# A change to a kernel

A Trainium2 kernel in raw Bass. Each change is traced through the code before it is run; then its result is given, and at the end why.

## The inputs

The reference program's inputs, by name, type and shape:

~~~text
x: float32 [2, 2048, 512]
ctx_2048: float32 [2, 154, 1024]
L0_attn_Wqkv: float32 [512, 1536]
L0_attn_bqkv: float32 [1536]
L0_attn_Wproj: float32 [512, 512]
L0_attn_bproj: float32 [512]
L0_attn_mapping: int32 [2048]
L0_xattn_Wq: float32 [512, 1024]
L0_xattn_Wkv: float32 [1024, 2048]
L0_xattn_null_kv: float32 [2, 64]
L0_xattn_Wout: float32 [1024, 512]
L0_xattn_ln_scale: float32 [512]
L0_xattn_ln_bias: float32 [512]
L0_ffn_Wr: float32 [512, 8]
L0_ffn_br: float32 [8]
L0_ffn_W1: float32 [8, 512, 512]
L0_ffn_b1: float32 [8, 512]
L0_ffn_W2: float32 [8, 512, 512]
L0_ffn_b2: float32 [8, 512]
~~~

## The kernel

This version passes the check below. Parts that the changes do not touch are left out, as marked.

~~~python
import concourse.bass as bass
from concourse import mybir
from concourse.alu_op_type import AluOpType as ALU
from contextlib import ExitStack
F32 = mybir.dt.float32
F32R = mybir.dt.float32r
I32 = mybir.dt.int32
ACT = mybir.ActivationFunctionType
AX = mybir.AxisListType
P = 128
B, M, D = 2, 2048, 512
T = B * M
NT = T // P
G = 4
NG = NT // G
KD = D // P
# ... lines 17 to 21 left out
EPS1 = 1e-5
# ... lines 23 to 33 left out
BURSTS = ((0, 3), (3, 6), (6, 8))
NS = len(BURSTS)
# ... lines 36 to 40 left out
def need(eng, sem, value):
    if not isinstance(value, int) or value > 0:
        eng.wait_ge(sem, value)
# ... lines 44 to 54 left out
def decoder_kernel(nc, x, ctx, wqkv, bqkv, wproj, bproj, mapping, wq2, wkv2, null_kv, wout, ln_scale, ln_bias,
                   wr, br, w1, b1, w2, b2, out):
# ... lines 57 to 64 left out
    with ExitStack() as keep:
# ... lines 66 to 114 left out
        with nc.Block() as block:
# ... lines 116 to 140 left out
            with ExitStack() as st:
                cross_attention(nc, block, sem, lambda *a: sb(*a, stack=st), tail, banks, x1_tiles, out_tiles, slots_dram, slot_tiles,
                                w1, w2, ident, upper, ones, minus_half, rev, token_int, token_f, lns_b, lnb_b,
                                br_b, wr_sb, k2, v2_main, v2_rest, early, big_h, big_l, tiles, turned_h, turned_l, wide, rows)
        release_sems()
        with ExitStack() as st:
            experts(nc, sem, lambda *a: sb(*a, stack=st), bank, slot_tiles, out_rows, w1, b1, w2, b2, ident,
                    big_h, big_l, tiles, turned_h, turned_l, wide, rows)
def setup(nc, block, sem, sb, bank, x_rows, ctx, wqkv, bqkv, wproj, bproj, mapping, wkv2, null_kv, ln_scale, ln_bias, wr, br,
# ... lines 150 to 220 left out
    def _(sp):
# ... lines 222 to 258 left out
        with nc.allow_non_contiguous_dma(reason="32 bytes of a row"):
# ... lines 260 to 316 left out
    def _(act):
# ... lines 318 to 343 left out
        for n in range(NC):
            split(n + 1)
            for c in range(HB if n < KB else 3):
                act.wait_ge(kv_done, m + 1)
                src = bank[2 + m % 3]
                if n < KB:
                    main, rest = (0, P) if c == 0 else (REM + 1, 0)
                    act.activation(k2[:, :, HB * n + c, main:main + P],
                                   src[:, 0:2 * P].rearrange("p (b k) -> p b k", b=B), ACT.Copy, scale=SCALE2)
                    act.activation(k2[:, :, HB * n + c, rest:rest + REM],
                                   src[:, 2 * P:2 * P + 64].rearrange("p (b k) -> p b k", b=B)[:, :, 0:REM],
                                   ACT.Copy, scale=SCALE2).then_inc(kv_evac, 1)
# ... lines 356 to 367 left out
        for c, place in ((0, LC), (1, REM)):
            act.activation(k2[:, :, c::2, place:place + 1],
                           null_k[:, 0:1].rearrange("p (a b c) -> p a b c", a=1, b=1)
                           .to_broadcast([P, B, KI // 2, 1]), ACT.Copy, scale=SCALE2)
# ... lines 372 to 389 left out
    def _(dve):
# ... lines 391 to 416 left out
        def norm(b):
# ... lines 418 to 426 left out
            dve.tensor_scalar(var_eps[:, :], mv[:, :, 1], EPS1, None, ALU.add).then_inc(xk_eps, 1)
# ... lines 428 to 590 left out
def self_attention(nc, block, sem, retire, sb, late, banks, x_rows, x_tiles, x1_tiles, ident, head_mask, minus_half, bproj_b, wq_h, wq_l,
# ... lines 592 to 606 left out
    top = sb("a_top", [P, 2, 2 * KD])
# ... lines 608 to 612 left out
    names = ("stats_done aggr_done eps_done rstd_done normed "
             "x_turned x_high x_low q_done q_evac k_ready v_ready s_done s_top s_shifted s_exp a_done sum_done "
# ... lines 615 to 626 left out
    def there(i):
        return 0 <= i < NG
    def tiled(n):
        return 0 <= n < NT
# ... lines 631 to 641 left out
    def _(sp):
# ... lines 643 to 674 left out
        for t in range(G):
            sp.wait_ge(x1_stored[t], 16 * NG)
    @block.gpsimd
    def _(pool):
        def segment(n, j):
            return pool.value_load(seg_tab[0:1, bass.ds(2 * n + j, 1)], min_val=0, max_val=B * NSEG - 1)
        def values(n):
            hold(pool, s["a_done"], n - 1)
            for j in range(2):
                g = segment(n, j)
                ins = pool.tensor_copy(v_seg[:, 2 * (n % 2) + j:2 * (n % 2) + j + 1, :], v1[:, bass.ds(g, 1), :])
            ins.then_inc(s["v_ready"], 1)
        def keys(n):
            hold(pool, s["s_done"], n - 1)
# ... lines 689 to 704 left out
        def step(i, t, n):
            if tiled(n + 1) and n >= 0:
                values(n + 1)
            if tiled(n + 2) and n >= 0:
                keys(n + 2)
            if t and i < NG:
# ... lines 711 to 735 left out
        values(0)
        pool.wait_ge(late["biases_loaded"], 16 * 6)
        for i in range(NG):
# ... lines 739 to 743 left out
    def _(act):
        def expo(n):
            act.wait_ge(s["s_shifted"], n + 1)
            act.activation(prob[:, n % 2, :], prob[:, n % 2, :], ACT.Exp, scale=SCALE1).then_inc(s["s_exp"], 1)
        def q_copy(i, c):
            act.wait_ge(s["q_done"], KD * i + c + 1)
            if i == NG:
# ... lines 751 to 782 left out
        def step(i, t, n):
            if t == 0:
                xt_copy(i + 1, 0)
                xt_copy(i + 1, 1)
                if tiled(n):
                    expo(n)
                xt_copy(i + 1, 2)
                xt_copy(i + 1, 3)
            elif i + 1 < NG:
# ... lines 792 to 795 left out
            if t == 3:
                q_copy(i + 1, 5 if i + 1 == NG else 3)
            if t in (1, 2) and tiled(n):
                expo(n + 1)
            if tiled(n):
                recip_copy(n)
            if t == 0 and tiled(n):
                expo(n + 1)
# ... lines 804 to 832 left out
        for i in range(NG):
# ... lines 834 to 837 left out
        q_copy(NG, 6)
        wo_split(1)
        first_expo(1)
        q_copy(NG, 7)
# ... lines 842 to 844 left out
    def _(dve):
        def row_stats(m):
# ... lines 847 to 855 left out
            dve.tensor_scalar(var_eps[:, k:k + 1], mv[:, k, 1:2], EPS1, None, ALU.add).then_inc(s["eps_done"], 1)
# ... lines 857 to 861 left out
        def shift(n):
            s3 = s_banks.rearrange("p h (j q) -> p h j q", q=BLK)
            dve.wait_ge(s["s_done"], n + 1)
            dve.tensor_reduce(top[:, n % 2, :].rearrange("p (h j) -> p h j", j=2), s3, AX.X, ALU.max)\
                .then_inc(s["s_top"], 1)
            dve.wait_ge(s["s_top"], n + 1)
            dve.tensor_tensor(prob[:, n % 2, :].rearrange("p (h j q) -> p h j q", j=2, q=BLK), s3,
                              top[:, n % 2, :].rearrange("p (h j q) -> p h j q", j=2, q=1)
# ... lines 870 to 1005 left out
        for i in range(NG):
# ... lines 1007 to 1010 left out
        dve.wait_ge(s["q_done"], KD * NG)
# ... lines 1012 to 1021 left out
    def _(pe):
# ... lines 1023 to 1029 left out
        def queries(i, c):
            pe.wait_ge(s["x_low"], G * (i + 1))
            need(pe, s["q_evac"], KD * i + c - 1)
            if i == NG:
                pe.wait_ge(s["w_low"], len(SPLIT_AT))
            for k in range(KD):
                last = product(pe, q_bank[c % 2][:, :],
                               [a[:, k, c * P:(c + 1) * P] for a in ((big_h, big_l) if i == NG else (wq_h, wq_l))],
                               [a[:, k, :] for a in (xt_h, xt_l)], k == 0, k == KD - 1)
            last.then_inc(s["q_done"], 1)
        def scores(n, mixed_before):
            i, t = n // G, n % G
            pe.wait_ge(s["q_evac"], KD * (i + 1))
            hold(pe, s["k_ready"], n + 1)
            hold(pe, s["s_shifted"], n)
            hold(pe, s["a_norm"], mixed_before)
            for j in range(2):
                for c in range(KD):
                    for h in range(4):
                        heads, keys = slice(32 * h, 32 * h + 32), slice(32 * c, 32 * c + 32)
                        last = pe.matmul(s_banks[keys, h, BLK * j:BLK * (j + 1)],
                                         k_seg[heads, 2 * (n % 2) + j, c, :],
                                         qt[heads, i % 2, c, t * P + BLK * j:t * P + BLK * (j + 1)],
                                         start=True, stop=True)
            last.then_inc(s["s_done"], 1)
# ... lines 1055 to 1067 left out
        def values(n, shifted_before):
            hold(pe, s["v_ready"], n + 1)
            hold(pe, s["s_exp"], n + 1)
            hold(pe, s["a_norm"], n)
            hold(pe, s["s_shifted"], shifted_before)
            for j in range(2):
                for h in range(4):
                    for c in range(KD):
                        heads, keys = slice(32 * h, 32 * h + 32), slice(32 * c, 32 * c + 32)
                        o = h * P + BLK * j
                        last = pe.matmul(a_banks[heads, c, BLK * j:BLK * (j + 1)],
                                         v_seg[keys, 2 * (n % 2) + j, heads], prob[keys, n % 2, o:o + BLK],
                                         start=True, stop=True)
            last.then_inc(s["a_done"], 1)
# ... lines 1082 to 1088 left out
        def first_scores(b):
# ... lines 1090 to 1094 left out
            pe.wait_ge(s["q_evac"], KD * NG + end)
# ... lines 1096 to 1101 left out
        def first(i, n):
# ... lines 1103 to 1109 left out
            if tiled(n):
                scores(n + 1, n)
            turn_x(i + 1, 3)
            if tiled(n):
                spread_recip(n)
                values(n, n + 2)
            queries(i + 1, 0)
        def middle(i, t, n):
            if tiled(n):
                sums(n)
                scores(n + 1, n)
                project(n - 1)
                spread_recip(n)
                values(n, n + 2)
            if i + 1 < NG:
# ... lines 1125 to 1128 left out
        def last(i, n):
            if tiled(n):
                sums(n)
            queries(i + 1, 5 if i + 1 == NG else 3)
            if tiled(n):
                spread_recip(n)
                values(n, n + 1)
                project(n - 1)
            if tiled(n + 1):
                scores(n + 1, n + 1)
# ... lines 1139 to 1168 left out
        scores(0, 0)
        for i in range(NG):
# ... lines 1171 to 1176 left out
        queries(NG, 6)
        first_scores(1)
        queries(NG, 7)
# ... lines 1180 to 1182 left out
def cross_attention(nc, block, sem, sb, late, banks, x1_tiles, out_tiles, slots_dram, slot_tiles, w1, w2, ident, upper,
# ... lines 1184 to 1202 left out
    before = sb("b_before", [P, G + 1, E])
# ... lines 1204 to 1206 left out
    names = ("padded wr_summed wr_negated x_loaded0 x_loaded1 x_loaded2 x_loaded3 x_normed x_turned "
             "x_high x_low q_done q_evac s_done s_max s_exp s_recip s_scaled pt_turned pt_evac pt_evac_act o_done "
             "ot_high ot_low w_done w_evac w_centred xr_biased x2_made y_turned y_evac l_done l_evac l_ready "
             "route_step route_exp counted counts_read routed scattered scatter_issued expert_high expert_low first_normed "
# ... lines 1211 to 1214 left out
    first_rows = [sem(f"b_first_rows{k}") for k in range(G)]
    expert_loaded = [sem("b_expert_loaded0"), sem("b_expert_loaded1")]
    ln = {k: {n: sem(f"b_{k}_{n}") for n in ("stats", "aggr", "eps", "rstd")} for k in kinds}
    s_banks, pt_bank, w_bank, q_bank, xy_bank = banks[:, 0:2, :], *(banks[:, k, :] for k in (2, 3, 4, 5))
    ot_bank = (banks[:, 6, :], banks[:, 7, :])
    NB = NG // B
    HERE = {0: 0, 1: 1, 2: 4, 3: 6}
    BATCHES = [(G * g, G) for g in range(NG - 1)] + [(NT - G, G - 1), (NT - 1, 1)]
    BASE = [sum(20 + c for _, c in BATCHES[:r]) for r in range(len(BATCHES))]
    TOPS, CHOSEN, READY = 2, 6, 13
    SENT = [16 * sum(c for _, c in BATCHES[:r]) for r in range(len(BATCHES) + 1)]
    LAST = len(BATCHES) - 1
    new_raw = qt[:, 0, :, :].rearrange("p c t -> p (c t)").rearrange("p (a n) -> p a n", a=2)
    new_h, new_l = (a[:, :, :].rearrange("p k n -> p (k n)").rearrange("p (m n) -> p m n", m=2) for a in (wq_h, wq_l))
    def run(step):
        for i in range(NG + 1):
            for t in range(G):
                step(i, t, G * i + t)
    def there(i):
        return 0 <= i < NG
    def tiled(n):
        return 0 <= n < NT
    def deferred(i, t):
        return t == 3 and there(i + 1)
    first_banks = [banks[:, k, :] for k in (0, 1, 3, 4)]
    def wo_part(a, u):
        return a[:, 2 * u:2 * u + 2, :]
    def row(n):
        return rows[:, n // G % 2, n % G, 0:D]
    @block.sync
    def _(sp):
        def load_rows(i):
            need(sp, s["scattered"], SENT[max(i - 1, 0)])
            for m in range(G * i, G * (i + 1)):
# ... lines 1249 to 1254 stand in the diff
            if t == 0 and there(i + 2):
# ... lines 1256 to 1266 stand in the diff
        run(step)
        for k in range(2 * G):
            sp.wait_ge(x2_stored[k], 16 * NT // (2 * G))
        sp.wait_ge(s["scattered"], SENT[LAST + 1])
        for k in range(G):
            sp.dma_start(rows[:, 0, k, :], slot_tiles[:, k, :]).then_inc(first_rows[k], 16)
    @block.gpsimd
    def _(pool):
        def power(kind, count):
            hold(pool, ln[kind]["eps"], count)
            k = (count - 1) % G if kind == "y" else 0
            pool.tensor_tensor(rstd[kind][:, k:k + 1], var_eps[kind][:, :], minus_half[:, 0:1], ALU.pow)\
                .then_inc(ln[kind]["rstd"], 1)
        def scatter(r):
            first, c = BATCHES[r]
            hold(pool, s["routed"], r + 1)
            for m in range(first, first + c):
                pool.indirect_dma_start(out=slots_dram, out_offset=bass.IndirectOffsetOnAxis(
                    ap=slot_idx[:, m % G:m % G + 1], axis=0), in_=rows[:, m // G % 2, m % G, :], in_offset=None)\
                    .then_inc(s["scattered"], 16)
        def step(i, t, n):
            if t == 3 and 0 < i < NG:
                scatter(i - 1)
            if t == 1 and there(i + 2):
                power("x", n)
            if n == NT - 1:
                power("y", n - 1)
                power("w", n)
            elif tiled(n - 2):
                power("y", n - 1)
            if n == NT + 1:
                scatter(LAST - 1)
                scatter(LAST)
                pool.sem_inc(s["scatter_issued"], 1)
            if tiled(n):
                hold(pool, xr_loaded[n % (2 * G)], 16 * (n // (2 * G) + 1))
                pool.tensor_tensor(row(n), row(n), lnb_b[:, :], ALU.add).then_inc(s["xr_biased"], 1)
# ... lines 1304 to 1311 left out
    def _(act):
        def expo(n, b):
            need(act, s["s_max"], NS * (n - 1) + b + 1)
            for j in range(*BURSTS[b]):
                for h in range(2):
                    o = (j - BURSTS[b][0]) * L2
                    last = act.activation(prob[:, n % 2, j, h:h + 2 * L2 - 1:2], s_banks[:, h, o:o + L2], ACT.Exp,
                                          bias=neg_top[:, n % 2, h, j:j + 1],
                                          accum_out=total[:, n % 2, h, j:j + 1])
            last.then_inc(s["s_exp"], 1)
# ... lines 1322 to 1324 left out
        def pt_copy(n, u):
            if u == 0:
                need(act, s["o_done"], n)
            need(act, s["pt_turned"], 5 * n + u + 1)
            act.activation(pt[:, 4 * u:4 * u + 4, :], pt_bank.rearrange("p (c t) -> p c t", c=4), ACT.Copy)\
                .then_inc(s["pt_evac_act"], 1)
# ... lines 1331 to 1335 left out
        def ot_copy(n, u):
            need(act, s["o_done"], n + 1)
            if u == 1:
                need(act, s["w_done"], n)
            act.activation(ot_h[:, 4 * u:4 * u + 4, :], ot_bank[u].rearrange("p (c t) -> p c t", c=4),
                           ACT.Copy).then_inc(s["ot_high"], 1)
        def w_copy(n):
            need(act, s["w_done"], n + 1)
            need(act, s["x2_made"], n)
            act.activation(ws[:, :], w_bank, ACT.Copy).then_inc(s["w_evac"], 1)
        def route_exp(r):
            need(act, s["route_step"], BASE[r] + TOPS)
            k = slice(BATCHES[r][0] % G, BATCHES[r][0] % G + BATCHES[r][1])
            act.activation(p_e[:, k, :], q_e[:, k, :], ACT.Exp).then_inc(s["route_exp"], 1)
        def turned_y(n):
            need(act, s["y_turned"], n + 1)
            act.activation(yt[:, :, :], xy_bank.rearrange("p (c t) -> p c t", c=KD), ACT.Copy)\
                .then_inc(s["y_evac"], 1)
        def wo_split(u):
            act.wait_ge(late["wo_loaded"][u], 16)
            act.activation(wo_part(wo_h, u), wo_part(late["wo_raw"], u), ACT.Copy).then_inc(late["wo_high"], 1)
        def opening():
            xt_copy(1, 0)
            xt_copy(1, 1)
            pt_copy(0, 0)
            xt_copy(1, 2)
            xt_copy(1, 3)
            act.wait_ge(s["padded"], 1)
            expo(1, 0)
            pt_copy(0, 2)
            wo_split(3)
            q_copy(1, 0)
            pt_copy(0, 3)
            expo(1, 1)
            q_copy(1, 1)
            expo(1, 2)
            ot_copy(0, 0)
            ot_copy(0, 1)
            q_copy(1, 2)
        def expert_split(k):
            m, cols = k // 4, slice(k % 4 * 512, k % 4 * 512 + 512)
# ... lines 1377 to 1386 stand in the diff
                route_exp(LAST - 1)
                w_copy(n - 1)
                turned_y(n - 1)
                route_exp(LAST)
                for k in range(G):
                    need(act, s["first_turned"], k + 1)
                    act.activation(xt_h[:, :, k * P:(k + 1) * P],
                                   first_banks[k].rearrange("p (k t) -> p k t", k=KD), ACT.Copy)\
                        .then_inc(s["first_high"], 1)
            if n >= NT:
                return
            if tiled(n):
                pt_copy(n, 0)
            if n == NT - 1:
                expert_split(6)
            if t == 2 and there(i - 1):
                route_exp(i - 1)
            if turning:
                xt_copy(i + 1, 0)
                xt_copy(i + 1, 1)
            if tiled(n + 1):
                expo(n + 1, 0)
            if tiled(n):
                pt_copy(n, 2)
            if turning:
                xt_copy(i + 1, 2)
            if tiled(n):
                pt_copy(n, 3)
            if turning:
# ... lines 1416 to 1423 stand in the diff
                q_copy(i + 1, 1)
            if not deferred(i, t) and tiled(n - 1):
                w_copy(n - 1)
            if t == 3 and querying:
                q_copy(i + 1, 7)
            if tiled(n - 2):
                turned_y(n - 2)
            if n == NT - 1:
# ... lines 1432 to 1439 stand in the diff
                ot_copy(n, 0)
            if deferred(i, t) and tiled(n - 1):
                w_copy(n - 1)
            if tiled(n):
                ot_copy(n, 1)
            if t in (1, 2) and querying:
                q_copy(i + 1, 2 * t + 1)
        run(step)
    @block.vector
    def _(dve):
        dve.memset(before[:, :, :], 0.0)
        def norm_stats(kind, count, src, eps):
            dve.bn_stats(stats[kind][:, :], src).then_inc(ln[kind]["stats"], 1)
            hold(dve, ln[kind]["stats"], count)
            both = mean_var(count - 1) if kind == "y" else mv[kind][:, :]
            dve.bn_aggr(both, stats[kind][:, :]).then_inc(ln[kind]["aggr"], 1)
            need(dve, ln[kind]["aggr"], count)
            dve.tensor_scalar(var_eps[kind][:, :], both[:, 1:2], eps, None, ALU.add)\
                .then_inc(ln[kind]["eps"], 1)
        def mean_var(n):
            return rows[:, n // G % 2, n % G, D + 2:D + 4]
        def top(n, b):
            first, end = BURSTS[b]
            need(dve, s["s_done"], NS * (n - 1) + b + 1)
            dve.tensor_reduce(neg_top[:, n % 2, :, first:end],
                              s_banks[:, :, 0:(end - first) * L2].rearrange("p h (j k) -> p h j k", k=L2), AX.X,
                              ALU.max, negate=True).then_inc(s["s_max"], 1)
        def scale(n, b):
            first, end = BURSTS[b]
            need(dve, s["s_exp"], NS * (n - 1) + b + 1)
            heads = recip[:, n % 2, :, first:end]
            dve.reciprocal(heads, total[:, n % 2, :, first:end]).then_inc(s["s_recip"], 1)
            need(dve, s["s_recip"], NS * (n - 1) + b + 1)
            p = prob[:, n % 2, first:end, 0:2 * L2].rearrange("p j (k h) -> p j k h", h=2)
            dve.tensor_tensor(p, p, heads.rearrange("p h (j k) -> p j k h", k=1)
                              .to_broadcast([P, end - first, L2, 2]), ALU.mult).then_inc(s["s_scaled"], 1)
        def pt_copy(n, u):
            need(dve, s["pt_turned"], 5 * n + u + 1)
            dve.tensor_copy(pt[:, 4 * u:4 * u + 4, :], pt_bank.rearrange("p (c t) -> p c t", c=4))\
                .then_inc(s["pt_evac"], 1)
# ... lines 1480 to 1485 left out
        def ot_copy(n, u):
            need(dve, s["ot_high"], 2 * n + u + 1)
            dve.tensor_tensor(ot_l[:, 4 * u:4 * u + 4, :], ot_bank[u].rearrange("p (c t) -> p c t", c=4),
                              ot_h[:, 4 * u:4 * u + 4, :].bitcast(F32), ALU.subtract).then_inc(s["ot_low"], 1)
        def w_stats(n):
            need(dve, s["w_evac"], n + 1)
            norm_stats("w", n + 1, ws[:, :], EPS2)
            dve.scalar_tensor_tensor(ws[:, :], ws[:, :], mv["w"][:, 0:1], lns_b[:, :], ALU.subtract, ALU.mult)\
                .then_inc(s["w_centred"], 1)
        def x_stats(i, k):
            need(dve, s[f"x_loaded{k}"], 16 * (i + 1))
            norm_stats("x", G * i + k + 1, xn[:, k, :], EPS1)
# ... lines 1498 to 1501 left out
        def add_residual(n):
            need(dve, s["w_centred"], n + 1)
            need(dve, ln["w"]["rstd"], n + 1)
            need(dve, s["xr_biased"], n + 1)
            dve.scalar_tensor_tensor(row(n), ws[:, :], rstd["w"][:, :], row(n), ALU.mult, ALU.add)\
                .then_inc(s["x2_made"], 1)
        def logits(n):
            need(dve, s["l_done"], n + 1)
            dve.scalar_tensor_tensor(logit[:, n % G, :], neg_wr[:, :], mean_var(n)[:, 0:1], xy_bank[:, 0:E],
                                     ALU.mult, ALU.add).then_inc(s["l_evac"], 1)
            need(dve, s["l_evac"], n + 1)
            need(dve, ln["y"]["rstd"], n + 1)
            dve.scalar_tensor_tensor(logit[:, n % G, :], logit[:, n % G, :], rstd["y"][:, n % G:n % G + 1],
                                     br_b[:, :], ALU.mult, ALU.add).then_inc(s["l_ready"], 1)
        def router(first, steps):
            for k, op in enumerate(steps):
# ... lines 1518 to 1526 left out
        def route_tops(r):
            c, k, _, _ = places(r)
            lg, top4, rank4 = logit[:, k, :], c4["top4"][:, k], c4["rank4"][:, k]
            need(dve, s["l_ready"], BATCHES[r][0] + c)
            router(BASE[r], [
                lambda: dve.tensor_reduce(top4, lg, AX.X, ALU.max),
                lambda: dve.tensor_tensor(q_e[:, k, :], lg, by8(top4, c), ALU.subtract),
                lambda: dve.tensor_tensor(r_e[:, k, :], lg, by8(top4, c), ALU.is_ge),
                lambda: dve.tensor_tensor(r_e[:, k, :], r_e[:, k, :], rev_by(c), ALU.mult),
                lambda: dve.tensor_reduce(rank4, r_e[:, k, :], AX.X, ALU.max),
                lambda: dve.tensor_tensor(onehot[:, k, :], rev_by(c), by8(rank4, c), ALU.is_equal),
            ])
        def route_gates(r):
            c, k, m, here = places(r)
            gate, slot, spare = c4["gate4"][:, k], c4["slot4"][:, k], token_f[:, m]
            def put(col):
                return here[:, k, col:col + 1].rearrange("p t a -> p (t a)")
            need(dve, s["route_exp"], r + 1)
            need(dve, ln["y"]["rstd"], BATCHES[r][0] + c)
            router(BASE[r] + CHOSEN, [
                lambda: dve.tensor_reduce(c4["sum4"][:, k], p_e[:, k, :], AX.X, ALU.add),
                lambda: dve.reciprocal(gate, c4["sum4"][:, k]),
                lambda: dve.tensor_tensor(put(D + 3), rstd["y"][:, k], gate, ALU.mult),
                lambda: dve.tensor_copy(put(D), gate),
                lambda: dve.tensor_scalar(put(D + 1).bitcast(I32), token_int[:, m], 0, None, ALU.add),
                lambda: dve.tensor_scalar(slot, c4["rank4"][:, k], -float(CAP), float(CAP * E - T), ALU.mult,
                                          ALU.add),
                lambda: dve.tensor_tensor(slot, slot, spare, ALU.subtract),
            ])
        def read_counts(r):
            need(dve, s["counted"], r + 1)
            need(dve, s["l_done"], BATCHES[r][0] + G + 1)
            dve.tensor_copy(counts[:, :, :, :].rearrange("p a t e -> p (a t e)"),
                            xy_bank[:, 64:64 + 2 * G * E]).then_inc(s["counts_read"], 1)
# ... lines 1561 to 1583 left out
        def first_scale():
            first, end = BURSTS[NS - 1]
            dve.wait_ge(late["e_exp"], NS)
            heads = recip[:, 0, :, first:end]
            dve.reciprocal(heads, total[:, 0, :, first:end]).then_inc(late["e_recip"], 1)
            dve.wait_ge(late["e_recip"], NS)
            p = prob[:, 0, first:end, 0:2 * L2].rearrange("p j (k h) -> p j k h", h=2)
            dve.tensor_tensor(p, p, heads.rearrange("p h (j k) -> p j k h", k=1)
                              .to_broadcast([P, end - first, L2, 2]), ALU.mult).then_inc(late["e_scaled"], 1)
        def wo_split(u):
            dve.wait_ge(late["wo_high"], u + 1)
            dve.tensor_tensor(wo_part(wo_l, u), wo_part(late["wo_raw"], u), wo_part(wo_h, u).bitcast(F32),
                              ALU.subtract).then_inc(late["wo_low"], 1)
        def opening():
            dve.memset(prob[:, 1, :, 2 * L2:PAIR], 0.0).then_inc(s["padded"], 1)
            xt_copy(1, 0)
            xt_copy(1, 1)
            first_scale()
            top(1, 0)
            xt_copy(1, 2)
            pt_copy(0, 1)
            xt_copy(1, 3)
            wo_split(2)
            scale(1, 0)
            wo_split(3)
            top(1, 1)
            pt_copy(0, 4)
            scale(1, 1)
            top(1, 2)
            scale(1, 2)
            ot_copy(0, 0)
            ot_copy(0, 1)
            dve.wait_ge(s["wr_summed"], 1)
            dve.tensor_scalar(neg_wr[:, :], w_bank[:, 0:E], -1.0, None, ALU.mult).then_inc(s["wr_negated"], 1)
        def expert_split(k):
            m, cols = k // 4, slice(k % 4 * 512, k % 4 * 512 + 512)
# ... lines 1620 to 1629 stand in the diff
                norm_stats("y", n - 1, row(n - 2), EPS1)
                logits(n - 2)
                route_tops(LAST - 1)
                route_gates(LAST - 1)
                w_stats(n - 1)
                add_residual(n - 1)
                need(dve, s["x2_made"], n)
                norm_stats("y", n, row(n - 1), EPS1)
                route_slots(LAST - 1)
                logits(n - 1)
                route_tops(LAST)
                route_gates(LAST)
                route_slots(LAST)
                need(dve, s["scatter_issued"], 1)
                for k in range(4, 8):
                    expert_split(k)
                for k in range(G):
                    dve.wait_ge(first_rows[k], 16)
                    dve.tensor_scalar(xn[:, k, :], rows[:, 0, k, 0:D], rows[:, 0, k, D + 2:D + 3],
                                      rows[:, 0, k, D + 3:D + 4], ALU.subtract, ALU.mult)\
                        .then_inc(s["first_normed"], 1)
                for k in range(G):
                    need(dve, s["first_high"], k + 1)
                    dve.tensor_tensor(xt_l[:, :, k * P:(k + 1) * P],
                                      first_banks[k].rearrange("p (k t) -> p k t", k=KD),
                                      xt_h[:, :, k * P:(k + 1) * P].bitcast(F32), ALU.subtract)\
                        .then_inc(s["first_low"], 1)
                need(dve, s["first_low"], G)
            if n >= NT:
                return
            if turning:
# ... lines 1661 to 1668 stand in the diff
                pt_copy(n, 1)
            if t == 1 and there(i + 2):
                x_stats(i, 0)
            if t == 2 and there(i - 1):
                route_gates(i - 1)
            if t == 3 and there(i - 1):
                route_slots(i - 1)
            if tiled(n + 1):
# ... lines 1677 to 1683 stand in the diff
                norm_stats("y", n - 1, row(n - 2), EPS1)
            if t == 1 and there(i + 2):
                x_norm(i, 0)
            if turning:
# ... lines 1688 to 1695 stand in the diff
                w_stats(n - 1)
            if t and there(i + 2):
                x_stats(i, t)
            if tiled(n + 1):
                if t == 0:
                    top(n + 1, 2)
                    scale(n + 1, 1)
                else:
                    scale(n + 1, 1)
                    top(n + 1, 2)
            if not deferred(i, t) and n != NT - 1 and tiled(n - 1):
                add_residual(n - 1)
            if t and there(i + 2):
                x_norm(i, t)
            if tiled(n + 1):
                scale(n + 1, 2)
            if tiled(n):
                ot_copy(n, 0)
            if n == NT - 1:
                add_residual(n - 1)
            if not deferred(i, t) and tiled(n):
                ot_copy(n, 1)
            if t == 2 and there(i - 1):
                read_counts(i - 1)
            if tiled(n - 2):
                logits(n - 2)
            if deferred(i, t) and tiled(n - 1):
                w_stats(n - 1)
            if deferred(i, t) and tiled(n):
                ot_copy(n, 1)
            if t == 1 and there(i - 1):
                route_tops(i - 1)
        run(step)
    @block.tensor
    def _(pe):
        def turn_p(n, u):
            if u == 0:
                need(pe, s["s_scaled"], NS * n)
            evac, value = ((s["pt_evac"], 2 * n), (s["pt_evac_act"], 3 * n + 1), (s["pt_evac"], 2 * n + 1),
                           (s["pt_evac_act"], 3 * n + 2), (s["pt_evac_act"], 3 * n + 3))[u]
            need(pe, evac, value)
            for k in range(4):
                if u == 0:
                    o = 2 * PAIR * k + 2 * P
                    src = flat[:, n % 2, o:o + P]
                else:
                    o = 2 * PAIR * (u - 1) + (k if k < 2 else PAIR + 2 * (REM + 1) + k - 2)
                    src = flat[:, n % 2, o:o + 2 * P - 1:2]
                last = pe.transpose(pt_bank[:, k * P:(k + 1) * P], src, ident[:, :])
            last.then_inc(s["pt_turned"], 1)
        def scores(n, b):
            first, end = BURSTS[b]
            need(pe, s["s_exp"], NS * (n - 1) + b)
            if n % G == 0:
                need(pe, s["q_evac"], KI * (n // G - 1) + end)
            for j in range(first, end):
                for h in range(2):
                    rows_h, o = slice(D2 * h, D2 * h + D2), (j - first) * L2
                    last = pe.matmul(s_banks[:, h, o:o + L2],
                                     qt[rows_h, n // G % 2, j, n % G * P:(n % G + 1) * P],
                                     k2[rows_h, n // (G * NB), j, :], start=True, stop=True)
            last.then_inc(s["s_done"], 1)
        def values(n):
# ... lines 1759 to 1785 left out
        def output(n, first, end):
            need(pe, s["ot_low"], 2 * n + first // 4 + 1)
            if first == 0:
                need(pe, s["w_evac"], n)
                if n == 0:
                    pe.wait_ge(s["wr_negated"], 1)
                    pe.wait_ge(late["wo_low"], 4)
            for c in range(first, end):
                w = 2 * (c % 4) + c // 4
                last = product(pe, w_bank, [a[:, c, :] for a in (ot_h, ot_l)],
                               [a[:, w, :] for a in (wo_h, wo_l)], c == 0, c == KI - 1)
            if end == KI:
                last.then_inc(s["w_done"], 1)
# ... lines 1799 to 1809 left out
        def turn_y(n):
            need(pe, s["x2_made"], n + 1)
            need(pe, s["l_evac"], n)
            need(pe, s["counts_read"], min((n - 1) // G, LAST - 1))
            need(pe, s["x_low"], min(G * ((n + 2) // G + 1), NT - G))
            for k in range(KD):
                last = pe.transpose(xy_bank[:, k * P:(k + 1) * P], row(n)[:, k * P:(k + 1) * P], ident[:, :])
            last.then_inc(s["y_turned"], 1)
        def count(r):
            first, c = BATCHES[r]
            if r < LAST - 1:
                bank = xy_bank
                need(pe, s["y_evac"], first + G + 1)
            else:
                bank = pt_bank
                need(pe, s["pt_evac"], 2 * NT)
                need(pe, s["route_step"], BASE[r - 1] + READY + BATCHES[r - 1][1] + 1)
            need(pe, s["route_step"], BASE[r] + CHOSEN)
            oh = onehot[:, first % G:first % G + c, :].rearrange("p t e -> p (t e)")
            pe.matmul(bank[:, 64:64 + c * E], upper[:, :], oh, start=True, stop=True)
            pe.matmul(bank[:, 64 + c * E:64 + 2 * c * E], ones[:, :], oh, start=True, stop=True)\
                .then_inc(s["counted"], 1)
        def logits(n):
            need(pe, s["y_evac"], n + 1)
            for k in range(KD):
                last = pe.matmul(xy_bank[:, 0:E], yt[:, k, :], wr_sb[:, k, :], start=k == 0, stop=k == KD - 1)
            last.then_inc(s["l_done"], 1)
        def step(i, t, n):
            if n == NT:
                output(n - 1, 0, 3)
                turn_y(n - 2)
                output(n - 1, 3, 4)
                output(n - 1, 4, 6)
                logits(n - 2)
                output(n - 1, 6, 8)
                count(LAST - 1)
                turn_y(n - 1)
                logits(n - 1)
                count(LAST)
                need(pe, s["s_exp"], NS * (NT - 1))
                need(pe, s["w_evac"], NT)
                need(pe, s["q_evac"], KI * (NG - 1))
                for k in range(G):
                    need(pe, s["first_normed"], k + 1)
                    for c in range(KD):
                        last = pe.transpose(first_banks[k][:, c * P:(c + 1) * P], xn[:, k, c * P:(c + 1) * P],
                                            ident[:, :])
                    last.then_inc(s["first_turned"], 1)
            if n >= NT:
                return
# ... lines 1860 to 1865 stand in the diff
                scores(n + 1, 0)
            if now:
                turn_p(n, 0)
            if turning:
                turn_x(i + 1, 0)
            if past:
                output(n - 1, 0, 2)
            if now:
                turn_p(n, 1)
            if turning:
                turn_x(i + 1, 1)
            if past:
                output(n - 1, 2, 4)
            if now:
                turn_p(n, 2)
            if turning:
                turn_x(i + 1, 2)
            if asked and t == 3:
                queries(i + 1, 6, 0, 2)
            elif past:
                output(n - 1, 4, 6)
            if now:
                turn_p(n, 3)
            if turning:
                turn_x(i + 1, 3)
            if asked and t == 3:
                queries(i + 1, 6, 2, 4)
            if ahead:
                scores(n + 1, 1)
            if past:
                if asked and t == 3:
                    output(n - 1, 4, 6)
                else:
                    output(n - 1, 6, 8)
            if asked and t == 1 and i:
                queries(i + 1, 1)
            if now:
                turn_p(n, 4)
            if asked and t == 3:
                queries(i + 1, 7)
            if shown:
                turn_y(n - 2)
            if asked and t < 3 and (i or t > 1):
                queries(i + 1, (0, 2, 4)[t])
            if past and asked and t == 3:
                output(n - 1, 6, 7)
            if ahead:
                scores(n + 1, 2)
            if now:
                values(n)
            if t == 2 and there(i - 1):
                count(i - 1)
            if shown:
                logits(n - 2)
            if past and asked and t == 3:
# ... lines 1921 to 1926 stand in the diff
            turn_x(1, 0)
            turn_x(1, 1)
            pe.wait_ge(late["e_exp"], NS)
            scores(1, 0)
            pe.wait_ge(late["e_scaled"], NS)
            turn_p(0, 0)
            turn_x(1, 2)
            turn_p(0, 1)
            turn_x(1, 3)
            turn_p(0, 2)
            queries(1, 0)
            turn_p(0, 3)
            scores(1, 1)
            queries(1, 1)
            turn_p(0, 4)
            scores(1, 2)
            values(0)
            for k in range(KD):
                last = pe.matmul(w_bank[:, 0:E], ones[:, :], wr_sb[:, k, :], start=k == 0, stop=k == KD - 1)
            last.then_inc(s["wr_summed"], 1)
            queries(1, 2)
        run(step)
def experts(nc, sem, sb, bank, slot_tiles, out_rows, w1, b1, w2, b2, ident, big_h, big_l, y, xt_h,
            xt_l, wide, rows):
    raw = wide[:, 0, :, :].rearrange("p c t -> p (c t)").rearrange("p (a n) -> p a n", a=2)
    w_h, w_l = ([a[:, :, :].rearrange("p k n -> p (k n)").rearrange("p (m k n) -> p m k n", m=2, k=KD),
                 sb(f"c_w_{k}", [P, 2, KD, D], F32R)] for k, a in (("h", big_h), ("l", big_l)))
    b1_col = sb("c_b1", [P, 2, KD])
    b2_b = sb("c_b2", [P, 2, D])
    gate, token = sb("c_gate", [P, 2, G]), sb("c_token", [P, 2, G], I32)
    base = sb("c_base", [P, 2, G, D])
    h = wide[:, 1, G:G + 2, :]
    ht_h, ht_l = sb("c_ht_h", [P, KD, G * P], F32R), sb("c_ht_l", [P, KD, G * P], F32R)
    res = wide[:, 1, 0:G, :]
# ... lines 1961 to 1979 left out
    with block as block:
        @block.sync
        def _(sp):
            def load(e, par):
                if not (isinstance(e, int) and e == 0):
# ... lines 1985 to 1989 left out
                    for m, w in enumerate((w1, w2)):
# ... lines 1991 to 2025 left out
        def _(act):
# ... lines 2027 to 2030 left out
            def scale_bias(e, par):
# ... lines 2032 to 2034 left out
                for k in range(G):
                    act.activation(base[:, par, k, :], b2_b[:, par, :], ACT.Copy, scale=rows[:, par, k, D:D + 1])\
# ... lines 2037 to 2168 left out
~~~

## The check

Each version is built for the chip and then run in the instruction-level simulator with its race detector on. The run must end, and the outputs must be finite and agree with the reference within bounds. A version can fail by a data race, a semaphore race, a deadlock, NaN or inf, wrong values, a read of memory that it has not written, or a refusal by the build. The simulator fills memory that was never written with NaN and refuses most reads of bytes that still belong to an earlier tile.

## Change 1, to the kernel above

~~~diff
--- before.py
+++ after.py
@@ -1249,6 +1249,11 @@
                 need(sp, x2_stored[m % (2 * G)], 16 * (m // (2 * G)))
                 sp.dma_start(row(m), x1_tiles[:, m, :]).then_inc(xr_loaded[m % (2 * G)], 16)
         def step(i, t, n):
+            if n == NT - G - 1:
+                need(sp, s["s_done"], NS * n)
+                for m, w in enumerate((w1, w2)):
+                    sp.dma_start(new_raw[:, m, :].rearrange("p (k n) -> p k n", k=KD),
+                                 w[0, :, :].rearrange("(k p) n -> p k n", p=P)).then_inc(expert_loaded[m], 16)
             if tiled(n - 2):
                 need(sp, s["x2_made"], n - 1)
                 sp.dma_start(out_tiles[:, n - 2, :], row(n - 2)).then_inc(x2_stored[(n - 2) % (2 * G)], 16)
@@ -1256,11 +1261,6 @@
                 for k in range(G):
                     need(sp, s["x_turned"], G * i + k + 1)
                     sp.dma_start(xn[:, k, :], x1_tiles[:, G * (i + 2) + k, :]).then_inc(s[f"x_loaded{k}"], 16)
-            if n == NT - G:
-                need(sp, s["s_done"], NS * (n - 1))
-                for m, w in enumerate((w1, w2)):
-                    sp.dma_start(new_raw[:, m, :].rearrange("p (k n) -> p k n", k=KD),
-                                 w[0, :, :].rearrange("(k p) n -> p k n", p=P)).then_inc(expert_loaded[m], 16)
             if t == 3 and there(i + 1):
                 load_rows(i + 1)
         load_rows(0)
@@ -1377,10 +1377,28 @@
             if k % 4 == 0:
                 act.wait_ge(expert_loaded[m], 16)
             act.activation(new_h[:, m, cols], new_raw[:, m, cols], ACT.Copy).then_inc(s["expert_high"], 1)
+        def closing(t, n):
+            pt_copy(n, 0)
+            if t == 2:
+                route_exp(NG - 2)
+            expo(n + 1, 0)
+            expert_split(2 * t)
+            pt_copy(n, 2)
+            pt_copy(n, 3)
+            expo(n + 1, 1)
+            w_copy(n - 1)
+            turned_y(n - 2)
+            expert_split(2 * t + 1)
+            expo(n + 1, 2)
+            ot_copy(n, 0)
+            ot_copy(n, 1)
         def step(i, t, n):
             turning, querying = t == 0 and there(i + 1), there(i + 1)
             if n == 0:
                 opening()
+                return
+            if i == NG - 1 and t < 3:
+                closing(t, n)
                 return
             if n == NT:
                 turned_y(n - 2)
@@ -1416,8 +1434,6 @@
                 xt_copy(i + 1, 3)
             if t == 3 and querying:
                 q_copy(i + 1, 6)
-            if i == NG - 1 and t < 3:
-                expert_split(2 * t)
             if tiled(n + 1):
                 expo(n + 1, 1)
             if t == 1 and i and querying:
@@ -1432,8 +1448,6 @@
                 expert_split(7)
             if t < 3 and querying and (i or t > 1):
                 q_copy(i + 1, (0, 2, 4)[t])
-            if i == NG - 1 and t < 3:
-                expert_split(2 * t + 1)
             if tiled(n + 1):
                 expo(n + 1, 2)
             if tiled(n):
@@ -1620,10 +1634,39 @@
             need(dve, s["expert_high"], k + 1)
             dve.tensor_tensor(new_l[:, m, cols], new_raw[:, m, cols], new_h[:, m, cols].bitcast(F32),
                               ALU.subtract).then_inc(s["expert_low"], 1)
+        def closing(t, n):
+            top(n + 1, 0)
+            pt_copy(n, 1)
+            if t == 2:
+                route_gates(NG - 2)
+            add_residual(n - 2)
+            need(dve, s["x2_made"], n - 1)
+            norm_stats("y", n - 1, row(n - 2), EPS1)
+            scale(n + 1, 0)
+            top(n + 1, 1)
+            if t:
+                expert_split(2 * t - 2)
+            pt_copy(n, 4)
+            scale(n + 1, 1)
+            top(n + 1, 2)
+            w_stats(n - 1)
+            scale(n + 1, 2)
+            ot_copy(n, 0)
+            ot_copy(n, 1)
+            if t == 2:
+                read_counts(NG - 2)
+            logits(n - 2)
+            if t == 1:
+                route_tops(NG - 2)
+            if t:
+                expert_split(2 * t - 1)
         def step(i, t, n):
             turning = t == 0 and there(i + 1)
             if n == 0:
                 opening()
+                return
+            if i == NG - 1 and t < 3:
+                closing(t, n)
                 return
             if n == NT:
                 need(dve, s["x2_made"], n - 1)
@@ -1661,8 +1704,6 @@
                 xt_copy(i + 1, 0)
             if tiled(n + 1):
                 top(n + 1, 0)
-            if i == NG - 1 and 0 < t < 3:
-                expert_split(2 * t - 2)
             if turning:
                 xt_copy(i + 1, 1)
             if tiled(n):
@@ -1677,7 +1718,7 @@
                 scale(n + 1, 0)
             if turning:
                 xt_copy(i + 1, 2)
-            if t == 0 and tiled(n - 2):
+            if (t == 0 or n == NT - 1) and tiled(n - 2):
                 add_residual(n - 2)
             if tiled(n - 2):
                 need(dve, s["x2_made"], n - 1)
@@ -1688,8 +1729,6 @@
                 xt_copy(i + 1, 3)
             if tiled(n + 1):
                 top(n + 1, 1)
-            if i == NG - 1 and 0 < t < 3:
-                expert_split(2 * t - 1)
             if tiled(n):
                 pt_copy(n, 4)
             if not deferred(i, t) and tiled(n - 1):
@@ -1860,6 +1899,9 @@
             if n == 0:
                 opening()
                 return
+            if i == NG - 1 and t < 3:
+                closing(t, n)
+                return
             past, now, ahead, asked = tiled(n - 1), tiled(n), tiled(n + 1), there(i + 1)
             turning, shown = asked and t == 0, tiled(n - 2)
             if ahead:
@@ -1921,6 +1963,24 @@
                 output(n - 1, 7, 8)
             if asked and t in (1, 2):
                 queries(i + 1, 2 * t + 1)
+        def closing(t, n):
+            scores(n + 1, 0)
+            turn_p(n, 0)
+            output(n - 1, 0, 2)
+            turn_p(n, 1)
+            output(n - 1, 2, 4)
+            turn_p(n, 2)
+            scores(n + 1, 1)
+            turn_p(n, 3)
+            output(n - 1, 4, 6)
+            turn_p(n, 4)
+            output(n - 1, 6, 8)
+            turn_y(n - 2)
+            scores(n + 1, 2)
+            values(n)
+            if t == 2:
+                count(NG - 2)
+            logits(n - 2)
         def opening():
             pe.wait_ge(late["normed"], NT + 2 * G)
             pe.wait_ge(late["x1_made"], NT)
~~~

### Trace

1. Hunks in order.
   - Sync: the w1/w2 load into `new_raw` (qt slot 0, `expert_loaded`) moves from n=28 (end part) to the head of n=27.
   - ACT: new `closing` for n=28, 29, 30 (pt, prob, ws, yt, `new_h`, ot_h), a dispatch in `step`, and two split sites removed.
   - DVE: new `closing` (neg_top, pt, rows, ws, prob, `new_l`, ot_l, logits), its dispatch, two split sites removed, and `add_residual(n - 2)` extended to n=31.
   - PE: dispatch plus a new `closing` (s_banks 0-1, pt_bank 2, w_bank 3, xy_bank 5, ot banks 6-7).

2. Constants: T=4096, NT=32, G=4, NG=8, NS=3. `i == NG - 1 and t < 3` gives n=28, 29, 30; n=31 keeps the general step.

3. Can the earlier load overwrite queries still in use? `need(sp, s["s_done"], NS * n)` at n=27 is 81, and the old `NS * (n - 1)` at n=28 is also 81. Each scores tile from 1 on adds 3, so 81 means scores(27,2) is done. Slot 0 (`n // G % 2`) holds group 6, tiles 24..27. During i=6, q_copy(7, c) fills slot 1, and no group 8 follows. The slot is free.

4. Can that wait block sync? scores(27,2) sits in PE step 26. Rows 28..31 come from load_rows(7), later in sync step 27, and no work of step 26 uses them. Stores of rows 25 and on follow after the wait. No cycle.

5. Is `new_h` (wq_h) still read by queries(7,7)? At n=27 ACT runs `q_copy(i + 1, 7)`, the last group-7 evacuation, before step 28. It orders ACT behind the last query product (the sibling copy's wait is on q_done; this one's body is left out). DVE writes `new_l` only after `expert_high`, which follows. Splits by ACT: 0,1 / 2,3 / 4,5, then 6,7 at n=31. DVE: none / 0,1 / 2,3, then 4..7 at NT. DVE split k needs high k+1; at t=1, values 1 and 2 came from ACT t=0. Each k is made once, in order.

6. Are the residual counts whole? Step 27 is deferred, so w_stats(26) comes near its end, before `ot_copy(n, 1)`, and add_residual(26) is outstanding.
   - n=28: add(26), w_stats(27).
   - n=29: add(27), w_stats(28).
   - n=30: add(28), w_stats(29).
   - n=31: `(t == 0 or n == NT - 1)` gives add(29), w_stats(30), and the later line gives add(30).
   - n=32: w_stats(31), add(31).

   No tile is skipped or repeated. Y statistics: norm y count n-1 reads row(n-2) after `need(dve, s["x2_made"], n - 1)`, which add(n-2) just before meets.

7. Can delaying the residual by one step let ws be overwritten? `w_copy(n-1)` holds `need(act, s["x2_made"], n)` with its own argument, so w_copy(27) needs 27, made by add(26); w_copy(28) needs 28, made by add(27); w_copy(30) needs 30, made by add(29) early in step 31. ws has one live tile at a time. The single `rstd["w"]` column and `var_eps["w"]`: the next statistics are issued after the add that waited for rstd, and the x2_made wait lies between. Closed.

8. Pool: at n=31 `scatter(6)` comes first and wants routed 7. DVE route_slots(6) at t=3 precedes add(29), so this does not wait on Pool's later power calls. Then power("y", 30) needs add(29), and power("w", 31) needs w_stats(30); DVE issues them in that order, and add(30) comes after. add(29) needs w rstd 30. The ordinary power("w", n) call is in omitted lines. Previously add(n-1) ran in step n for n=28..30, so that power was already produced before the next step's y power; the later consumer asks for nothing earlier.

9. PE against ACT, n=28. scores(29,0) needs s_exp 84, from expo(28,2) in step 27. turn_p(28,0) needs pt_evac 56; turn_p(28,1) needs pt_evac_act 85 from pt_copy(28,0); turn_p(28,2) needs pt_evac 57, DVE pt_copy 1. The moved scores(29,1) needs s_exp 85: ACT issues expo(29,0) before pt_copy 2, waiting only on s_max 85, which DVE top(29,0) gives first. turn_p(28,3) needs 86, pt_copy 2; ACT's intervening expert_split(0) waits only on the DMA. turn_p(28,4) needs 87, pt_copy 3. DVE reaches pt_copy 4 after top(29,1), already fed. No loop.

10. Second half: output(27,6,8) gives w_done 28; w_copy(27) then needs x2_made 27, made early. turn_y(26) needs x2_made 27 and l_evac 26. turned_y(26) follows, then expo(29,2). scores(29,2) needs s_exp 86, expo(29,1), issued before w_copy. DVE w_stats(27) waits w_evac 28 and scale(29,2) waits s_exp 87; both producers are ahead. ot_copy(28,1) on ACT needs w_done 28. n=29 and n=30 repeat this with values shifted by one tile. The omitted `values` body keeps its position after every turn and pt copy.

11. Do the PSUM banks collide? The Trainium skill's PSUM page says two engines touching one bank and quadrant together raise an error, so each handoff needs a wait. The pt_bank alternation is step 9. s_banks are rewritten only after expo of the prior burst, and expo itself waits for that burst's top. w_bank is restarted after w_evac n-1 and xy_bank after l_evac. The w_bank group is interleaved only with other banks, so no foreign start clears its bits.

12. Router, t=1 and t=2. logits(27) precedes route_tops(6), which needs l_ready 28. route_exp(6) in ACT step 30 follows those tops. route_gates(6) needs y rstd 28, from step 29, and reads the four columns before norm y 29 permits power to overwrite column 0. count(6) needs y_evac 29, from turned_y(28), ahead of it; then logits(28) gives l_done 29, which read_counts(6) requires. turn_y(29) in step 31 needs counts_read 7, made in step 30.

13. Names: every `closing` is defined before `run(step)` executes; it takes the same operands and dtypes and adds no buffer. scores(31) is made at n=30, and n=31 has none ahead.

14. Weighing: the riskiest change is the one-step delay of add_residual across single-buffered ws; w_copy's x2_made wait and the n=31 condition close it. The early DMA into qt slot 0 is closed by s_done 81. No cycle, missing write or unordered access was found, so the forecast is a pass, with residual risk in omitted waits.

Verdict before the run: it passes the check (chance of passing: 90 in 100).

### Result

The version passed the check. It also gave the right result on a Trainium2 chip.

## Why change 1 passed

A near version failed with a data race:

~~~text
RaceCondition: Single-core race (core 0)
READ(b_y_rstd) without proper synchronization with prior op WRITE(b_y_rstd) which is Pool instruction #395, but this READ is only synchronized with Pool instructions through #394.
Prior Instruction I-10254 :  PL TensorTensor out=[dt.float32@b_y_rstd_set:[[4, 128], [1, 1]]] in=[dt.float32@b_y_var_set:[[1, 128], [1, 1]], dt.float32@minus_half_set:[[4, 128], [1, 1]]] op=AluOpType.pow  update:S[b_y_rstd]++1
[cut]
~~~

From that version to this one:

~~~diff
--- before.py
+++ after.py
@@ -1638,4 +1638,6 @@
             top(n + 1, 0)
             pt_copy(n, 1)
+            if t == 2:
+                route_gates(NG - 2)
             add_residual(n - 2)
             need(dve, s["x2_made"], n - 1)
@@ -1646,6 +1648,4 @@
                 expert_split(2 * t - 2)
             pt_copy(n, 4)
-            if t == 2:
-                route_gates(NG - 2)
             scale(n + 1, 1)
             top(n + 1, 2)
~~~

The easy place to break is `rstd["y"]`, which has four columns reused by tile. Batch 6 covers tiles 24 to 27, and `route_gates(6)` waits for y rstd 28 and then reads all four columns. In the step for n=30, `norm_stats("y", n - 1, ...)` raises the y eps count to 29. This releases Pool's `power("y", 29)`, whose column is (29-1)%4 = 0, still holding tile 24's value. Here `route_gates(NG - 2)` stands before that call on DVE, so eps 29 cannot be signalled until the gates instruction that reads rstd has been issued and followed by waited router steps (the body of `router` is left out).

The near version put it after `pt_copy(n, 4)`, behind the statistics. Its message names the pair's buffer: a read of `b_y_rstd` covered only through Pool #394, against the write in #395. That write is very likely `power("y", 29)`, one past the awaited 28. On a chip tile 24's product could then use tile 28's rstd (not run).

The earlier kernel's general step had the same protection: `route_gates(i - 1)` stands above `norm_stats("y", ...)`. The rule, that a wait for count 28 does not cover write 29 into a reused column, comes from the code and the message.

The trace in hindsight. The decisive step is 12: it gives the y rstd wait of 28, places the gates ahead of norm y 29, and names column 0 as the one overwritten. That is the hazard in the near version's run. The recount agrees: s_done 81 = 3·27, s_exp 84 to 87, pt_evac 56 and 57, pt_evac_act 85 to 87, and counts_read 7. Step 14 ranks the residual delay across `ws` as the riskiest change, while the near version broke on the rstd columns. Steps 5, 8 and 10 rest partly on left-out lines: the second `q_copy` body, the ordinary `power("w", ...)` call and the body of `values`. The simulator pass settles those doubts for this schedule in the simulator, and the reported chip run gave the right result.

To carry over. When an engine's steps are rewritten by hand, check that a batched read of a buffer reused by tile is issued before the signal that lets another engine write the next tile into the same column; a wait on the batch's last count does not hold back the write after it.
